# A change to a kernel

A Trainium2 kernel in raw Bass. Each change is traced through the code before it is run; then its result is given, and at the end why.

## The inputs

From the reference program:

~~~python
kernel_name = 'mk_gnn_resnorm_d4_gnn_r64_590b6a'
~~~

The reference program's inputs, by name, type and shape:

~~~text
x: float32 [50000, 256]
src: int32 [25000]
dst: int32 [25000]
edge_type_16: int32 [25000]
edge_type_24: int32 [25000]
edge_weight: float32 [25000]
L0_gnn_W: float32 [256, 512]
L0_gnn_gamma: float32 [256]
L0_gnn_beta: float32 [256]
L1_gnn_W1: float32 [16, 64, 4, 4]
L1_gnn_root1: float32 [256, 256]
L1_gnn_bias1: float32 [256]
L1_gnn_W2: float32 [16, 64, 4, 4]
L1_gnn_root2: float32 [256, 256]
L1_gnn_bias2: float32 [256]
L2_gnn_relation_emb: float32 [24, 256]
L2_gnn_fc_w: float32 [256, 512]
L2_gnn_fc_b: float32 [256]
L3_gnn_W1: float32 [256, 256]
L3_gnn_b1: float32 [256]
L3_gnn_W2: float32 [256, 256]
L3_gnn_b2: float32 [256]
~~~

## The kernel

This version passes the check below. Parts that the changes do not touch are left out, as marked.

~~~python
from contextlib import ExitStack
import numpy as np
import concourse.bass as bass
from concourse import mybir
F32 = mybir.dt.float32
BF16 = mybir.dt.bfloat16
F16 = mybir.dt.float16
I32 = mybir.dt.int32
ALU = mybir.AluOpType
ACT = mybir.ActivationFunctionType
AX = mybir.AxisListType
P = 128
# ... lines 13 to 15 left out
RING = 8
# ... lines 17 to 21 left out
ITEMS = ITEM_CHUNKS * P
R1, R2 = 16, 24
GROUP = 32
K3 = 3 * GROUP
EPS = 1e-5
FAR = 1 << 20
assert EP * EC == N_EDGES and max(R1, R2) < GROUP
OTHER, NODE, KIND, WEIGHT = range(4)
LOAD, STORE, LAST = range(3)
class Graph:
    def __init__(self, sb, name):
        self.meta = sb(f"{name}_meta", [P, ITEMS, 4], F32)
# ... lines 34 to 62 left out
def row_of(eng, graph, field, item):
    return eng.value_load(graph.table[0:1, field, bass.ds(item, 1)], min_val=0, max_val=ALL_ROWS - P)
def load_groups(eng, graph):
    return eng.value_load(graph.groups[0:1, 0:1], min_val=1, max_val=-(-MAX_ITEMS // RING))
def move_tiles(sp, graph, s, tiles, source, result, target, later=(), lead=0):
# ... lines 68 to 70 left out
    def rows_of(n, field, first_item):
        sp.load(regs[n], graph.table[0:1, field, bass.ds(first_item, RING)])
        return [sp.snap(r, min_val=0, max_val=ALL_ROWS - P) for r in regs[n]]
    def load(stream, row, slot, used=None):
# ... lines 75 to 77 left out
        sp.dma_start(buffer[:, slot, :], origin[bass.ds(row, P), :]).then_inc(loaded[slot], 16)
# ... lines 79 to 92 left out
    with sp.Fori(0, groups) as g:
        rows = rows_of("store", STORE, g * RING)
        next_rows = {n: rows_of(n, LOAD, (g + 1) * RING + n) for n in leads}
        for k in range(RING):
# ... lines 97 to 102 left out
            sp.dma_start(target[bass.ds(rows[k], P), :], result[:, k, :]).then_inc(s["stored"][k], 16)
# ... lines 104 to 112 left out
def gather_rows(pool, graph, s, index, gathered, source, extra=0, more=None):
# ... lines 114 to 122 left out
    def gather(item, slot):
        pool.tensor_copy(index[:, slot, :], graph.meta[:, bass.ds(item, 1), OTHER].bitcast(I32))\
# ... lines 125 to 127 left out
        pool.indirect_dma_start(gathered[:, slot, 0:D], None, source[0:N_NODES, :],
                                bass.IndirectOffsetOnAxis(ap=index[:, slot, :], axis=0),
# ... lines 130 to 169 left out
class Constants:
    def __init__(self, sb):
        self.iota16 = sb("iota16", [P, TILES + 1], F16)
# ... lines 173 to 184 left out
        self.before = sb("before", [P, P], BF16)
        self.not_before = sb("not_before", [P, P], BF16)
def make_constants(nc, c):
    with Phase(nc, "const") as ph:
        made, numbered, spared = ph.sem("made"), ph.sem("numbered"), ph.sem("spared")
        with nc.Block() as block:
            @block.vector
            def _(dve):
# ... lines 193 to 195 left out
                chain.step(dve.tensor_scalar(c.spare[:], c.spare_i[:], float(P), float(ROWS), ALU.mult, ALU.add))
            @block.gpsimd
            def _(pool):
                chain = Chain(pool, made)
                loose = dict(allow_small_or_imprecise_dtypes=True, channel_multiplier=0)
                pool.iota(c.iota16[:], [[1, TILES + 1]], 0, **loose)
                pool.iota(c.iota[:], [[1, TILES + 1]], 0, **loose)
                pool.iota(c.iota_kind[:], [[0, 3], [1, GROUP]], 0, **loose)
# ... lines 204 to 207 left out
                for t in (c.ident, c.ident_b, c.before, c.zeros_b, c.zero_row):
# ... lines 209 to 211 left out
                for t in (c.ident, c.ident_b):
                    chain.step(pool.affine_select(out=t[:], in_=t[:], compare_op=ALU.not_equal, fill=1.0, base=0,
                                                  pattern=[[-1, P]], channel_multiplier=1))
                chain.step(pool.affine_select(out=c.before[:], in_=c.before[:], compare_op=ALU.is_ge, fill=1.0,
# ... lines 216 to 218 left out
def sort_edges(nc, c, arrays, graphs, item_records):
    src, dst, kind16, kind24, weight = arrays
    HALF = RING // 2
    with Phase(nc, "sort") as ph:
# ... lines 223 to 247 left out
        with nc.Block() as block:
            @block.sync
            def _(sp):
# ... lines 251 to 254 left out
                for o in range(2):
                    sp.dma_start(item_records[o].rearrange("(p i) f -> p i f", p=P), graphs[o].meta[:])\
# ... lines 257 to 259 left out
            def _(dve):
# ... lines 261 to 263 left out
                for o in range(2):
# ... lines 265 to 268 left out
                    dve.tensor_copy(rec[:, o, :, NODE], local_i[:, o, :])
                dve.tensor_copy(rec[:, 1, :, KIND], raw[:, 2, :])
                dve.tensor_copy(rec[:, 0, :, KIND], raw[:, 3, :])
# ... lines 272 to 275 left out
                def make(column, k, sem):
                    for o in range(2):
                        a = dve.snap(column + o * (EC + 1)) if not isinstance(column, int) else column + o * (EC + 1)
                        dve.tensor_scalar(onehot[0:EP, o, k, :], c.iota16[0:EP, :], flat(bucket)[:, bass.ds(a, 1)], None,
                                          ALU.is_equal).then_inc(sem, 1)
                with dve.Fori(0, EC // RING) as g:
                    for k in range(RING):
                        dve.wait_ge(s_hist, (g * RING + k) * 2 + 2)
                        make(g * RING + k, k, s_hot)
                dve.wait_ge(s_hist, 2 * (EC + RING))
                for o in range(2):
                    b = graphs[o].buckets
                    chain.step(dve.tensor_scalar(b["int"][:], hist[o][:], float(P - 1), None, ALU.add))
                    chain.step(dve.tensor_single_scalar(b["int2"][:], b["int"][:], 7, op=ALU.logical_shift_right))
                    chain.step(dve.tensor_scalar(b["count"][:], b["int2"][:], 1.0, None, ALU.max))
                    chain.step(dve.tensor_tensor_scan(b["end"][:], c.ones_row[:], b["count"][:], 0.0, ALU.mult, ALU.add))
# ... lines 292 to 294 left out
                make(0, 0, s_hot2)
                with dve.Fori(0, EC // RING) as g:
                    for half in range(2):
                        step = g * 2 + half
                        for q in range(HALF):
                            k = half * HALF + q
                            column = g * RING + k
                            make(column + 1, (k + 1) % RING, s_hot2)
                            for o in range(2):
                                a = dve.snap(column + o * (EC + 1))
                                dve.wait_ge(s_rank, column * 2 + (o + 1))
                                dve.scalar_tensor_tensor(junk[0:EP, o, :], c.iota[0:EP, :], flat(bucket)[:, bass.ds(a, 1)],
                                                         rank[o][0:EP, :], ALU.is_equal, ALU.mult,
# ... lines 308 to 316 left out
                        dve.scalar_tensor_tensor(place[:, half], lane_i[:, half], float(ITEMS), item_i[:, half],
                                                 ALU.mult, ALU.add).then_inc(s_placed, 1)
            @block.scalar
            def _(act):
                act.wait_ge(s_rec, 1)
                with act.Fori(0, EC // RING) as g:
                    for half in range(2):
# ... lines 324 to 326 left out
                        act.copy(slot_rec[:, half], rec[:, :, bass.ds(column, HALF), :]).then_inc(s_staged, 1)
            @block.tensor
            def _(pe):
# ... lines 330 to 344 left out
                with pe.Fori(0, EC // RING) as g:
                    for k in range(RING):
                        column = g * RING + k
                        for o in range(2):
                            pe.wait_ge(s_hot2, column * 2 + (o + 1))
                            pe.matmul(rank[o][0:EP, :], c.before[0:EP, 0:EP], onehot[0:EP, o, k, :], start=False,
# ... lines 351 to 356 left out
            def _(pool):
                for g in graphs:
                    pool.memset(g.meta[:, :, KIND:], 0.0).then_inc(s_empty, 1)
                    pool.memset(g.meta[:, :, NODE], -1.0)
                    pool.memset(g.meta[:, :, OTHER].bitcast(I32), FAR).then_inc(s_empty, 1)
# ... lines 362 to 364 left out
                def scatter(step, half):
# ... lines 366 to 369 left out
                    for q in range(HALF):
                        for o in range(2):
                            pool.indirect_dma_start(item_records[o][:],
                                                    bass.IndirectOffsetOnAxis(ap=place[:, half, o, q:q + 1], axis=0),
                                                    slot_rec[:, half, o, q, :], None).then_inc(s_out[half], 16)
                def free(half, lap):
                    pool.wait_ge(s_out[half], lap * out_per_half)
# ... lines 377 to 386 left out
def make_items(nc, c, graphs, item_records, item_rows):
    with Phase(nc, "items") as ph:
# ... lines 389 to 399 left out
        with nc.Block() as block:
            @block.vector
            def _(dve):
                chain = Chain(dve, s_v)
                for o in range(2):
                    b = graphs[o].buckets
                    n = TILES
                    for q in range(ITEM_CHUNKS):
                        item = c.item_id[:, q:q + 1]
                        chain.step(dve.tensor_scalar(junk[:, 0:n], b["end"][:, 0:n], item, 0.0, ALU.is_le, ALU.add,
                                                     accum_out=tile_id[:, o, q:q + 1]))
                        for what, out in (("base", base), ("end", end)):
                            chain.step(dve.scalar_tensor_tensor(junk[:, 0:n], c.iota[:, 0:n], tile_id[:, o, q:q + 1],
                                                                b[what][:, 0:n], ALU.is_equal, ALU.mult,
# ... lines 414 to 416 left out
                    chain.step(dve.tensor_scalar(v[:, KEEP, :], tmp[:], 0.0, None, ALU.not_equal))
                    chain.step(dve.tensor_scalar(v[:, LOAD, :], tile_id[:, o, :], float(TILES - 1), float(P), ALU.min, ALU.mult))
                    chain.step(dve.tensor_scalar(v[:, LAST, :], end[:], -1.0, 0.0, ALU.add, ALU.max))
                    chain.step(dve.tensor_tensor(tmp[:], end[:], c.item_id[:], ALU.subtract))
                    chain.step(dve.tensor_scalar(tmp[:], tmp[:], 1.0, None, ALU.is_equal))
                    chain.step(dve.tensor_tensor(tmp2[:], v[:, LOAD, :], c.spare[:], ALU.subtract))
                    chain.step(dve.tensor_tensor(tmp2[:], tmp2[:], tmp[:], ALU.mult))
                    chain.step(dve.tensor_tensor(v[:, STORE, :], tmp2[:], c.spare[:], ALU.add))
                    chain.step(dve.tensor_copy(ints[:, o, :, :], v[:, 0:3, :]))
                    chain.step(dve.tensor_scalar(gi[:, o:o + 1], b["end"][:, n - 1:n], float(RING - 1), None, ALU.add))
# ... lines 427 to 430 left out
            def _(sp):
                for o in range(2):
                    sp.dma_start(graphs[o].meta[:], item_records[o].rearrange("(p i) f -> p i f", p=P)).then_inc(s_in, 16)
# ... lines 434 to 447 left out
def pass_wait(eng, s, sem, value):
    eng.wait_ge(sem, value)
    eng.sem_inc(s["passed"], 1)
def one_hot(dve, c, graph, out, item, weight, sem):
    dve.tensor_scalar(out, c.iota[:, 0:P], graph.meta[:, bass.ds(item, 1), NODE],
                      weight, ALU.is_equal, ALU.mult).then_inc(sem, 1)
class Pair:
    def __init__(self, group, n):
# ... lines 456 to 458 left out
        self.lap = group + n // PAIRS
        self.both = slice(self.slot, self.slot + 2)
    def each(self):
        return [(self.item + q, self.slot + q) for q in range(2)]
# ... lines 463 to 466 left out
def run_pairs(eng, graph, steps):
    groups = load_groups(eng, graph)
    for n in range(-max(ahead for _, ahead in steps), 0):
        for step, ahead in steps:
            if n + ahead >= 0:
                step(Pair(0, n + ahead))
    with eng.Fori(0, groups) as g:
        for n in range(PAIRS):
            for step, ahead in steps:
                step(Pair(g, n + ahead))
class Norm:
# ... lines 478 to 497 left out
    def invert(self, dve, pair):
# ... lines 499 to 504 left out
    def apply(self, act, s, pair, result, values, scale=None):
        pass_wait(act, s, self.shifted, pair.number + 1)
        for _, k in pair.each():
            act.wait_ge(s["stored"][k], (pair.lap + 1) * 16)
            act.activation(result[:, k, :], values[:, k, :], ACT.Identity,
                           scale=(self.scale if scale is None else scale)[:, k:k + 1], bias=self.bias[:, k:k + 1]).then_inc(s["out_ready"], 1)
def mean_layer(nc, c, graph, w, gamma, beta, eps, x_in, x_out):
    with Phase(nc, "l0") as ph:
# ... lines 513 to 521 left out
        for k in ("turned", "made", "a_done", "acc", "xt", "b_done", "products", "scaled", "shifted", "summed"):
            s[k] = ph.sem(k)
        inner, outer = Norm(ph, "inner", eps), Norm(ph, "outer", eps)
        with nc.Block() as block:
# ... lines 526 to 532 left out
            def _(dve):
                def make(pair):
                    for j, k in pair.each():
                        one_hot(dve, c, graph, hot[:, k, :], j, graph.meta[:, bass.ds(j, 1), WEIGHT], s["made"])
                def accumulate(pair):
                    for j, k in pair.each():
                        pass_wait(dve, s, s["a_done"], j + 1)
                        dve.wait_ge(s["acc"], j + 1)
                        dve.scalar_tensor_tensor(agg_t[:, k, :], agg_t[:, (k - 1) % RING, :],
                                                 graph.keep[:, bass.ds(j, 1)], ps_a[k % 2], ALU.mult, ALU.add)\
                            .then_inc(s["acc"], 1)
                        one_hot(dve, c, graph, hot[:, (k + 2) % RING, :], j + 2, graph.meta[:, bass.ds(j + 2, 1), WEIGHT],
                                s["made"])
# ... lines 546 to 548 left out
                def combine(pair):
                    for j, k in pair.each():
                        dve.scalar_tensor_tensor(scaled[:, k, :], products[:, k, :], inner.minus_mean[:, k:k + 1],
                                                 gamma[:], ALU.add, ALU.mult).then_inc(s["scaled"], 1)
                    pair.wait(dve, inner.scaled)
                    for j, k in pair.each():
                        dve.wait_ge(s["scaled"], j + 1)
                        dve.scalar_tensor_tensor(shifted[:, k, :], scaled[:, k, :], inner.scale[:, k:k + 1], beta[:],
                                                 ALU.mult, ALU.add).then_inc(s["shifted"], 1)
                    for j, k in pair.each():
                        dve.wait_ge(s["shifted"], j + 1)
                        dve.scalar_tensor_tensor(summed[:, k, :], shifted[:, k, :], 0.0, x[:, k, :], ALU.max, ALU.add,
# ... lines 561 to 568 left out
                make(Pair(0, 0))
                run_pairs(dve, graph, ((lambda p: inner.invert(dve, p), 1), (centre_inner, 2), (combine, 1),
                                       (lambda p: outer.invert(dve, p), 0), (lambda p: outer.shift(dve, p), 0),
# ... lines 572 to 587 left out
            def _(pe):
                def gather_sum(pair):
                    for j, k in pair.each():
                        pe.wait_ge(s["in_g"][k], (pair.lap + 1) * 16)
                        pe.wait_ge(s["made"], j + 1)
# ... lines 593 to 596 left out
                def turn(pair):
                    for j, k in pair.each():
                        pe.wait_ge(s["in_x"][k], (pair.lap + 1) * 16)
# ... lines 600 to 612 left out
def count_edges(nc, c, graph, node_rows):
    HALF = RING // 2
    with Phase(nc, "count") as ph:
        hot = ph.sb("hot", [P, RING, P], BF16)
        kind = ph.sb("kind", [P, RING, R1], BF16)
# ... lines 618 to 627 left out
        s = {k: ph.sem(k) for k in ("made", "counted", "taken", "zeroed", "passed", "turned", "named", "named_out",
                                    "summed", "hot_t", "kind2", "looked", "own", "shared", "chain", "last")}
        row_in = [ph.sem(f"row{h}") for h in range(2)]
        with nc.Block() as block:
            @block.sync
            def _(sp):
# ... lines 634 to 640 left out
                with sp.Fori(0, (groups + 1) // 2) as pair:
                    for h in range(2):
                        first = sp.snap((pair + 1) * 2 * RING + h * RING, min_val=0, max_val=ITEMS - RING)
                        sp.wait_ge(s["hot_t"], pair * 2 + (h + 1))
                        sp.dma_start(row[:, h], node_rows[bass.ds(first, RING), :].partition_broadcast(P))\
# ... lines 646 to 650 left out
            def _(dve):
                def kinds(out, item, n):
                    return dve.tensor_tensor(out, graph.meta[:, bass.ds(item, n), KIND].unsqueeze(2).broadcast_to([P, n, R1]),
                                             c.iota[:, 0:R1].unsqueeze(1).broadcast_to([P, n, R1]), ALU.is_equal)
                def make(item, half):
                    for q in range(HALF):
                        dve.tensor_scalar(hot[:, half * HALF + q, :], c.iota16[:, 0:P],
                                          graph.meta[:, bass.ds(item + q, 1), NODE], None, ALU.is_equal)
                    kinds(kind[:, half * HALF:(half + 1) * HALF, :], item, HALF).then_inc(s["made"], 1)
# ... lines 660 to 662 left out
                make(0, 0)
                make(HALF, 1)
                with dve.Fori(0, groups) as g:
                    for half in range(2):
                        pass_wait(dve, s, s["counted"], g * 2 + half + 1)
                        make((g + 1) * RING + half * HALF, half)
# ... lines 669 to 671 left out
                for r in range(R1):
                    last = dve.tensor_tensor_scan(total[:, r, :], graph.keep[:], window[:, r, :], 0.0, ALU.mult, ALU.add)
                last.then_inc(s["summed"], 1)
                def look(j, g, h, lap):
                    dve.wait_ge(row_in[h], (lap + 1) * 16)
                    dve.sem_inc(s["passed"], 1)
                    dve.tensor_scalar(hot_t[:, h], row[:, h], c.item_id[:, 0:1], None, ALU.is_equal).then_inc(s["hot_t"], 1)
                    kinds(kind2[:, h], j, RING).then_inc(s["kind2"], 1)
                def take(j, g, h):
# ... lines 681 to 683 left out
                    pass_wait(dve, s, s["own"], g + 1)
                    dve.tensor_reduce(graph.share[:, bass.ds(j, RING)], own[:, h], AX.X, ALU.add).then_inc(s["shared"], 1)
# ... lines 686 to 699 left out
            def _(act):
# ... lines 701 to 706 left out
                with act.Fori(0, groups) as g:
                    for half in range(2):
                        pass_wait(act, s, s["counted"], g * 2 + half + 1)
                        act.copy(window[:, :, bass.ds(g * RING + half * HALF, HALF)],
                                 ps_c[half].rearrange("p (k r) -> p r k", r=R1)).then_inc(s["taken"], 1)
            @block.tensor
            def _(pe):
                for q in range(ITEM_CHUNKS):
                    if q:
                        pe.wait_ge(s["named"], q)
                    pe.transpose(ps_n, graph.meta[:, q * P:(q + 1) * P, NODE], c.ident[:]).then_inc(s["turned"], 1)
                groups = load_groups(pe, graph)
                with pe.Fori(0, groups) as g:
                    for half in range(2):
                        pe.wait_ge(s["made"], g * 2 + half + 1)
                        pe.wait_ge(s["taken"], g * 2 + half + 1)
                        for q in range(HALF):
                            k = half * HALF + q
                            last = pe.matmul(ps_c[half][:, q * R1:(q + 1) * R1], hot[:, k, :], kind[:, k, :],
# ... lines 726 to 729 left out
                with pe.Fori(0, (groups + 1) // 2) as pair:
                    for h in range(2):
                        g = pair * 2 + h
                        pe.load(regs, graph.table[0:1, LAST, bass.ds(g * RING, RING)])
                        pass_wait(pe, s, s["hot_t"], g + 1)
                        for k in range(RING):
                            item = pe.snap(regs[k], min_val=0, max_val=ITEMS - 1)
                            last = pe.matmul(ps_e[h][:, k * R1:(k + 1) * R1], hot_t[:, h, k, :],
                                             total[:, :, bass.ds(item, 1)].rearrange("p r k -> p (r k)"), start=True, stop=True)
                        last.then_inc(s["looked"], 1)
def relation_layer(nc, c, graph, name, root, table, bias, eps, x_in, x_out, residual=None):
    with Phase(nc, name) as ph:
# ... lines 742 to 746 left out
        kind = ph.sb("kind", [P, RING, K3], BF16)
        first = ph.sb("first", [P, RING], F32)
# ... lines 749 to 760 left out
        with nc.Block() as block:
# ... lines 762 to 766 left out
            def _(pool):
                def add_bias(pair):
                    for j, k in pair.each():
                        pool.wait_ge(s["stored"][k], (pair.lap + 1) * 16)
                        pool.sem_inc(s["passed"], 1)
                        if residual is None:
                            pool.wait_ge(s["total"], j + 2)
                            pool.sem_inc(s["passed"], 1)
                            pool.tensor_tensor(biased[:, k, :], total[:, k, :], bias[:], ALU.add).then_inc(s["biased"], 1)
                        else:
                            pool.wait_ge(s["in_res"][k], (pair.lap + 1) * 16)
                            pool.sem_inc(s["passed"], 1)
                            pool.tensor_tensor(biased[:, k, :], res[:, k, :], bias[:], ALU.add).then_inc(s["res_done"], 1)
                gather_rows(pool, graph, s, index, gathered, x_in, more=(add_bias, 0 if residual is None else 3))
            @block.vector
            def _(dve):
                def make_kind(pair):
                    dve.tensor_scalar(first[:, pair.both], graph.keep[:, bass.ds(pair.item, 2)], -1.0, 1.0, ALU.mult, ALU.add)
                    for j, k in pair.each():
                        dve.tensor_scalar(kind[:, k, :], c.iota_kind[:], graph.meta[:, bass.ds(j, 1), KIND], None,
                                          ALU.is_equal).then_inc(s["made_kind"], 1)
                def make_hot(pair):
                    for j, k in pair.each():
                        one_hot(dve, c, graph, hot[:, k, :], j, graph.share[:, bass.ds(j, 1)], s["made_hot"])
                def multiply(pair):
                    if not isinstance(pair.number, int) or pair.number > 0:
                        pass_wait(dve, s, s["message"], pair.item)
                    for j, k in pair.each():
                        dve.wait_ge(s["in_g"][k], (pair.lap + 1) * 16)
# ... lines 796 to 800 left out
                def add_parts(pair):
                    for j, k in pair.each():
                        dve.wait_ge(s["multiplied"], j + 1)
                        dve.tensor_tensor(message[:, k % 4], part[:, k % 2, 0:2, :], part[:, k % 2, 2:4, :], ALU.add)\
                            .then_inc(s["message"], 1)
                def add_up(pair):
                    pass_wait(dve, s, s["b_done"], pair.number + 1)
                    for j, k in pair.each():
                        dve.wait_ge(s["total"], j + 1)
                        dve.scalar_tensor_tensor(total[:, k, :], total[:, (k - 1) % RING, :],
                                                 graph.keep[:, bass.ds(j, 1)], ps_b[k // 2 % 2][:, k % 2, :],
                                                 ALU.mult, ALU.add).then_inc(s["total"], 1)
                def add_residual(pair):
                    pass_wait(dve, s, s["res_done"], pair.item + 2)
                    for j, k in pair.each():
                        dve.wait_ge(s["total"], j + 2)
                        dve.scalar_tensor_tensor(summed[:, k, :], total[:, k, :], 1.0, biased[:, k, :], ALU.mult, ALU.add,
# ... lines 818 to 825 left out
                if residual is None:
                    run_pairs(dve, graph, ((add_up, 1), (multiply, 3), (make_hot, 3), (add_parts, 3), (make_kind, 6)))
                else:
                    run_pairs(dve, graph, ((add_up, 1), (multiply, 3), (add_residual, 1), (make_hot, 3), (add_parts, 3),
                                           (lambda p: norm.invert(dve, p), 0), (make_kind, 6),
                                           (lambda p: norm.shift(dve, p), 0), (centre, 1)))
            @block.scalar
            def _(act):
                def evacuate(pair):
# ... lines 835 to 837 left out
                    for j, k in pair.each():
                        act.activation(x_t[:, k, :], ps_x[:, k % 2, :], ACT.Copy, scale=first[:, k:k + 1])\
                            .then_inc(s["xt"], 1)
                def relu(pair):
                    for j, k in pair.each():
                        act.wait_ge(s["stored"][k], (pair.lap + 1) * 16)
# ... lines 844 to 851 left out
            def _(pe):
                def turn(pair):
                    if not isinstance(pair.number, int) or pair.number > 0:
                        pe.wait_ge(s["xt"], pair.item)
                    for j, k in pair.each():
                        pe.wait_ge(s["made_kind"], j + 1)
                        pe.transpose(ps_k[0:K3, k % 2 * P:(k % 2 + 1) * P], kind[:, k, :], c.ident_b[:])
                        pe.wait_ge(s["in_x"][k], (pair.lap + 1) * 16)
# ... lines 860 to 882 left out
def interaction_layer(nc, c, graph, w1, w2, bias, eps, x_in, x_out):
    with Phase(nc, "l3") as ph:
# ... lines 885 to 896 left out
        for k in ("made", "turned", "a_done", "acc", "xt", "mix", "b_done", "biased", "leaky", "squared", "rooted",
# ... lines 898 to 900 left out
        with nc.Block() as block:
# ... lines 902 to 908 left out
            def _(dve):
                def make(pair):
                    for j, k in pair.each():
                        one_hot(dve, c, graph, hot[:, k, :], j, graph.meta[:, bass.ds(j, 1), WEIGHT], s["made"])
                def accumulate(pair):
                    for j, k in pair.each():
                        pass_wait(dve, s, s["a_done"], j + 1)
                        dve.wait_ge(s["acc"], j + 1)
                        dve.scalar_tensor_tensor(agg_t[:, k, :], agg_t[:, (k - 1) % RING, :],
                                                 graph.keep[:, bass.ds(j, 1)], ps_a[k % 2], ALU.mult, ALU.add)\
                            .then_inc(s["acc"], 1)
                        one_hot(dve, c, graph, hot[:, (k + 2) % RING, :], j + 2, graph.meta[:, bass.ds(j + 2, 1), WEIGHT],
                                s["made"])
                def mix(pair):
                    pair.wait_items(dve, s["xt"])
                    for j, k in pair.each():
                        dve.wait_ge(s["acc"], j + 2)
                        dve.scalar_tensor_tensor(mix_t[:, k, :], x_t[:, k, :], 1.0, agg_t[:, k, :], ALU.add, ALU.mult)\
                            .then_inc(s["mix"], 1)
                def activate(pair):
                    for j, k in pair.each():
                        dve.wait_ge(s["b_done"], j + 1)
                        dve.tensor_tensor(biased[:, k, :], ps_b[k % 4], bias[:], ALU.add).then_inc(s["biased"], 1)
# ... lines 932 to 935 left out
                def guard(pair):
# ... lines 937 to 939 left out
                def invert(pair):
                    pair.wait(dve, s["guarded"])
                    dve.reciprocal(inverse[:, pair.both], guarded[:, pair.both]).then_inc(s["inverted"], 1)
                def add(pair):
                    pair.wait(dve, s["inverted"])
                    for j, k in pair.each():
                        dve.scalar_tensor_tensor(summed[:, k, :], leaky[:, k, :], inverse[:, k:k + 1], x[:, k, :],
                                                 ALU.mult, ALU.add, accum_out=norm.sum[:, k:k + 1]).then_inc(s["summed"], 1)
# ... lines 948 to 954 left out
                make(Pair(0, 0))
                run_pairs(dve, graph, ((guard, 1), (mix, 3), (invert, 1), (activate, 2), (add, 1),
                                       (lambda p: norm.invert(dve, p), 0), (lambda p: norm.shift(dve, p), 0),
                                       (accumulate, 5), (centre, 1)))
            @block.scalar
            def _(act):
# ... lines 961 to 964 left out
                def measure(pair):
# ... lines 966 to 971 left out
                run_pairs(act, graph, ((lambda p: norm.spread(act, p, summed), 0), (measure, 2), (evacuate, 4),
                                       (lambda p: norm.apply(act, s, p, result, summed), 0)))
            @block.tensor
            def _(pe):
                def gather_sum(pair):
                    for j, k in pair.each():
                        pe.wait_ge(s["in_g"][k], (pair.lap + 1) * 16)
                        pe.wait_ge(s["made"], j + 1)
# ... lines 980 to 983 left out
                def turn(pair):
                    for j, k in pair.each():
                        pe.wait_ge(s["in_x"][k], (pair.lap + 1) * 16)
# ... lines 987 to 1001 left out
MASK = -1e30
# ... lines 1003 to 1005 left out
class InverseRoot:
    def __init__(self, ph, name):
        self.v, self.log, self.y, self.a, self.b, self.root = (
            ph.sb(f"{name}_{k}", [P, RING], F32) for k in ("v", "log", "y", "a", "b", "root"))
        self.have_v, self.logged, self.first, self.s_a, self.s_b, self.done = (
            ph.sem(f"{name}_{k}") for k in ("have_v", "logged", "first", "s_a", "s_b", "done"))
    def guess(self, act, shift, pair):
# ... lines 1013 to 1015 left out
        act.activation(self.y[:, pair.both], self.log[:, pair.both], ACT.Exp, scale=-0.5, bias=shift[:])\
            .then_inc(self.first, 1)
    def square(self, dve, pair):
        pair.wait(dve, self.first)
        dve.tensor_tensor(self.a[:, pair.both], self.y[:, pair.both], self.y[:, pair.both], ALU.mult).then_inc(self.s_a, 1)
    def weigh(self, dve, pair):
        pair.wait(dve, self.s_a)
        dve.scalar_tensor_tensor(self.b[:, pair.both], self.a[:, pair.both], -0.5, self.v[:, pair.both], ALU.mult, ALU.mult)\
            .then_inc(self.s_b, 1)
    def improve(self, dve, pair):
        pair.wait(dve, self.s_b)
        dve.scalar_tensor_tensor(self.root[:, pair.both], self.b[:, pair.both], 1.5, self.y[:, pair.both], ALU.add, ALU.mult)\
            .then_inc(self.done, 1)
def attention_hop(nc, c, graph, name, head_w, tail_w, shift, x_in, x_out, residual=None):
    last_hop = residual is not None
    r = 2 if last_hop else 0
    Q = 4
    with Phase(nc, name) as ph:
        x, x_again, agg, y, result = (ph.sb(k, [P, RING, D], F32) for k in ("x", "x_again", "agg", "y", "result"))
        res, summed = (ph.sb(k, [P, RING, D], F32) for k in ("res", "summed")) if last_hop else (None, None)
        gathered = ph.sb("gathered", [P, RING, D + 1], F32)
        index = ph.sb("index", [P, RING, 1], I32)
        kind = ph.sb("kind", [P, RING, GROUP], F32)
        mask = ph.sb("mask", [P, RING, P], BF16)
        kind_t = ph.sb("kind_t", [GROUP, RING, P], F32)
        x_t = ph.sb("x_t", [P, Q, D], F32)
        head_t = ph.sb("head_t", [GROUP, Q, P], F32)
# ... lines 1043 to 1047 left out
        top, top_leaky, minus_max, scale_old, fresh, denom, guarded, inverse, total_sq, sums = (
            ph.sb(k, [P, RING], F32) for k in ("top", "top_leaky", "minus_max", "scale_old", "fresh", "denom", "guarded",
# ... lines 1050 to 1059 left out
        ps_g = ph.ps("g", [P, 2, D])
        s = ring_sems(ph, "turned", "agg_done", last_hop)
        for k in ("made", "turned", "evacuated", "projected", "ht", "tail", "diag", "e_done", "fifth", "minus", "top",
                  "leaky", "old", "mm", "expo", "t_done", "expo_t", "agg_done", "c1", "c2", "den", "agg", "guarded",
                  "inverted", "y", "squared", "summed"):
            s[k] = ph.sem(k)
        in_again = [ph.sem(f"in_again{k}") for k in range(RING)]
        inv = InverseRoot(ph, "inv")
        if last_hop:
            norm, inv2 = Norm(ph, "norm", None), InverseRoot(ph, "inv2")
        with nc.Block() as block:
            @block.sync
            def _(sp):
                later = [(x_again, x_in, in_again, s["y"], 0)]
                if last_hop:
                    later.append((res, residual, s["in_res"], s["summed"], 0))
                move_tiles(sp, graph, s, x, x_in, result, x_out, later, lead=8 + 2 * r)
            @block.gpsimd
            def _(pool):
# ... lines 1079 to 1090 stand in the diff
                        dve.wait_ge(s["in_g"][k], (pair.lap + 1) * 16)
                        dve.sem_inc(s["passed"], 1)
                        dve.tensor_tensor_reduce(out=junk[:, k % 2], in0=gathered[:, k, :], in1=ps_w[k % 2][:, 0:D + 1],
                                                 scale=1.0, scalar=0.0, op0=ALU.mult, op1=ALU.add,
                                                 accum_out=tail[:, k:k + 1]).then_inc(s["tail"], 1)
                def diagonal(pair):
                    for j, k in pair.each():
                        dve.wait_ge(s["tail"], j + 1)
                        dve.tensor_scalar(diag[:, k % Q, :], c.ident[:], tail[:, k:k + 1], None, ALU.mult)\
                            .then_inc(s["diag"], 1)
                def maximum(pair):
                    q = slice(pair.slot % Q, pair.slot % Q + 2)
                    scores = ps_e[pair.slot // 2 % 2][:, 0:2, :]
                    pair.wait(dve, s["fifth"])
                    dve.tensor_reduce(top[:, pair.both], scores, AX.X, ALU.max).then_inc(s["top"], 1)
                    dve.scalar_tensor_tensor(minus[:, q, 0:P], scores, -1.0, fifth[:, q, :], ALU.mult, ALU.min)\
                        .then_inc(s["minus"], 1)
                    pair.wait(dve, s["top"])
                    dve.scalar_tensor_tensor(top_leaky[:, pair.both], top[:, pair.both], 0.2, top[:, pair.both], ALU.mult,
                                             ALU.max).then_inc(s["leaky"], 1)
                def old_maximum(j, k):
                    pass_wait(dve, s, s["mm"], j + 1)
                    dve.scalar_tensor_tensor(minus[:, k % Q, P:P + 1], minus_max[:, (k - 1) % RING:(k - 1) % RING + 1],
                                             graph.keep[:, bass.ds(j, 1)], restart[:, bass.ds(j, 1)], ALU.mult, ALU.add)\
                        .then_inc(s["old"], 1)
                def new_maximum(pair, j, k):
                    pass_wait(dve, s, s["leaky"], pair.number + 1)
                    dve.wait_ge(s["old"], j + 1)
                    dve.scalar_tensor_tensor(minus_max[:, k:k + 1], top_leaky[:, k:k + 1], -1.0, minus[:, k % Q, P:P + 1],
                                             ALU.mult, ALU.min).then_inc(s["mm"], 1)
                def rescale(pair):
                    corr = expo[:, pair.both, P]
                    pair.wait_items(dve, s["expo"])
# ... lines 1124 to 1139 stand in the diff
                        .then_inc(s["guarded"], 1)
                def invert(pair):
                    pair.wait(dve, s["guarded"])
                    dve.reciprocal(inverse[:, pair.both], guarded[:, pair.both]).then_inc(s["inverted"], 1)
# ... lines 1144 to 1150 stand in the diff
                def have_square(pair):
                    pair.wait_items(dve, s["squared"])
                    dve.tensor_scalar(inv.v[:, pair.both], total_sq[:, pair.both], TINY, None, ALU.max).then_inc(inv.have_v, 1)
                def add_residual(pair):
                    pass_wait(dve, s, inv.done, pair.number + 1)
                    for j, k in pair.each():
                        dve.wait_ge(s["in_res"][k], (pair.lap + 1) * 16)
                        dve.scalar_tensor_tensor(summed[:, k, :], y[:, k, :], inv.root[:, k:k + 1], res[:, k, :],
                                                 ALU.mult, ALU.add, accum_out=norm.sum[:, k:k + 1]).then_inc(s["summed"], 1)
                def centre(pair):
                    pair.wait_items(dve, s["summed"])
                    norm.centre(dve, pair)
                def have_variance(pair):
                    pair.wait_items(dve, norm.squared)
                    dve.tensor_scalar(inv2.v[:, pair.both], norm.squares[:, pair.both], 1.0 / D, EPS, ALU.mult, ALU.add)\
                        .then_inc(inv2.have_v, 1)
                def shift_bias(pair):
                    pair.wait(dve, inv2.done)
                    dve.tensor_tensor(norm.bias[:, pair.both], norm.minus_mean[:, pair.both], inv2.root[:, pair.both],
                                      ALU.mult).then_inc(norm.shifted, 1)
                for buffer in (agg, denom, minus_max):
                    dve.memset(buffer[:], 0.0)
                dve.tensor_scalar(restart[:], graph.keep[:], FLOOR, -FLOOR, ALU.mult, ALU.add).then_inc(s["zeroed"], 1)
                dve.memset(result[:], 0.0).then_inc(s["zeroed"], 1)
                dve.wait_ge(s["zeroed"], 2)
                dve.sem_inc(s["mm"], 1)
                dve.sem_inc(s["agg"], 1)
                first, second = (lambda pair: pair.each()[0]), (lambda pair: pair.each()[1])
# ... lines 1179 to 1194 stand in the diff
                def exponentials(pair):
                    for j, k in pair.each():
                        act.wait_ge(s["mm"], j + 2)
                        act.activation(expo[:, k, :], minus[:, k % Q, :], ACT.Exp, scale=-1.0,
                                       bias=minus_max[:, k:k + 1], accum_out=sums[:, k:k + 1]).then_inc(s["expo"], 1)
                def leak(pair):
                    q = slice(pair.slot % Q, pair.slot % Q + 2)
                    pair.wait(act, s["e_done"])
                    act.activation(fifth[:, q, :], ps_e[pair.slot // 2 % 2][:, 0:2, :], ACT.Copy, scale=-0.2)\
                        .then_inc(s["fifth"], 1)
                def measure(pair):
                    for j, k in pair.each():
                        act.wait_ge(s["y"], j + 1)
                        act.activation(squares[:, k % 2, :], y[:, k, :], ACT.Square, accum_out=total_sq[:, k:k + 1])\
                            .then_inc(s["squared"], 1)
                def turned_exponentials(pair):
                    q = slice(pair.slot % Q, pair.slot % Q + 2)
                    pair.wait(act, s["t_done"])
                    act.copy(expo_t[:, q, :], ps_t[:, 0:2, :]).then_inc(s["expo_t"], 1)
                def heads(pair):
                    q = slice(pair.slot % Q, pair.slot % Q + 2)
                    pair.wait(act, s["projected"])
                    act.copy(head_t[0:R2, q, :], ps_kh[0:R2, 1]).then_inc(s["ht"], 1)
                def evacuate(pair):
                    q = slice(pair.slot % Q, pair.slot % Q + 2)
                    pair.wait_items(act, s["turned"])
                    act.copy(x_t[:, q, :], ps_x[:])
                    act.copy(kind_t[:, pair.both, :], ps_kh[0:GROUP, 0]).then_inc(s["evacuated"], 1)
                def scale_rows(pair):
                    pass_wait(act, s, inv.done, pair.number + 1)
                    for _, k in pair.each():
                        act.wait_ge(s["stored"][k], (pair.lap + 1) * 16)
# ... lines 1227 to 1238 stand in the diff
                def turn(pair):
                    dynamic = not isinstance(pair.number, int)
                    if dynamic or pair.number > 0:
                        pe.wait_ge(s["evacuated"], pair.number)
                    if dynamic or pair.number > 1:
                        pe.wait_ge(s["ht"], pair.number - 1)
                    for j, k in pair.each():
                        pe.wait_ge(s["made"], j + 1)
                        pe.transpose(ps_kh[0:GROUP, 0, k % 2, :], kind[:, k, :], c.ident[:])
                        pe.wait_ge(s["in_x"][k], (pair.lap + 1) * 16)
                        for f in range(2):
                            last = pe.transpose(ps_x[:, k % 2, f * P:(f + 1) * P], x[:, k, f * P:(f + 1) * P], c.ident[:])
                        last.then_inc(s["turned"], 1)
                def project(pair):
                    q = slice(pair.slot % Q, pair.slot % Q + 2)
# ... lines 1254 to 1263 left out
                def scores(pair):
                    pair.wait(pe, s["ht"])
                    for j, k in pair.each():
                        out = ps_e[k // 2 % 2][:, k % 2, :]
                        pe.matmul(out, mask[:, k, :], c.ident_b[:], start=True, stop=False)
# ... lines 1269 to 1277 left out
                def aggregate(pair):
                    pair.wait(pe, s["expo_t"])
                    pe.wait_ge(s["agg"], pair.item + 1)
                    for j, k in pair.each():
                        pe.wait_ge(s["in_g"][k], (pair.lap + 1) * 16)
                        pe.matmul(ps_g[:, k % 2, :], expo_t[:, k % Q, :], gathered[:, k, 0:D], start=True, stop=True)\
# ... lines 1284 to 1286 left out
class Weights:
    def __init__(self, sb):
# ... lines 1289 to 1293 left out
        self.head = sb("head_w", [P, 2, GROUP], F32)
        self.tail = sb("tail_w", [GROUP, D + 1], F32)
# ... lines 1296 to 1299 left out
def load_weights(nc, c, w, a):
    with Phase(nc, "weights") as ph:
# ... lines 1302 to 1310 left out
        with nc.Block() as block:
            @block.sync
            def _(sp):
# ... lines 1314 to 1334 left out
                for k in range(2):
                    for part in range(3):
                        sp.dma_start(full[k][part * GROUP:part * GROUP + R1, :], a[f"L1_gnn_W{k + 1}"]).then_inc(s_in, 16)
# ... lines 1338 to 1341 left out
            def _(dve):
# ... lines 1343 to 1348 left out
                for k in range(2):
                    source = full[k]
                    for part in range(3):
                        rows = slice(part * GROUP, (part + 1) * GROUP)
# ... lines 1353 to 1356 left out
                chain.step(dve.tensor_tensor(w.l3_bias[:], w.l3_bias[:], bias2[:], ALU.add))
                dve.wait_ge(s_fc, 1)
                for f in range(2):
                    chain.step(dve.tensor_copy(w.head[:, f, 0:R2], ps_h[:, f * GROUP:f * GROUP + R2]))
                chain.step(dve.tensor_copy(w.tail[0:R2, :], ps_t[0:R2, 0:D + 1]))
            @block.tensor
            def _(pe):
                pe.wait_ge(s_in, 20 * 16)
                for f in range(2):
                    for b in range(2):
                        pe.matmul(ps_h[:, f * GROUP:f * GROUP + R2], fc[:, b, f * P:(f + 1) * P], rel[:, b, :],
# ... lines 1368 to 1411 left out
def kernel(**inputs):
# ... lines 1413 to 1416 left out
    aps = {k[3:]: nc.dram_tensor(k, v.shape, mybir.dt.from_np(v.dtype), kind="ExternalInput").ap()
           for k, v in arrays.items()}
    out = nc.dram_tensor("out", (ALL_ROWS, D), F32, kind="ExternalOutput").ap()
# ... lines 1420 to 1422 left out
~~~

## The check

Each version is built for the chip and then run in the instruction-level simulator with its race detector on. The run must end, and the outputs must be finite and agree with the reference within bounds. A version can fail by a data race, a semaphore race, a deadlock, NaN or inf, wrong values, a read of memory that it has not written, or a refusal by the build. The simulator fills memory that was never written with NaN and refuses most reads of bytes that still belong to an earlier tile.

## Change 1, to the kernel above

~~~diff
--- before.py
+++ after.py
@@ -1079,12 +1079,11 @@
                 gather_rows(pool, graph, s, index, gathered, x_in, extra=2 * r + 2)
             @block.vector
             def _(dve):
-                def make(pair):
-                    for j, k in pair.each():
-                        dve.tensor_scalar(kind[:, k, :], c.iota16[:, 0:GROUP], graph.meta[:, bass.ds(j, 1), KIND], None,
-                                          ALU.is_equal)
-                        dve.tensor_scalar(mask[:, k, :], c.iota16[:, 0:P], graph.meta[:, bass.ds(j, 1), NODE], MASK,
-                                          ALU.not_equal, ALU.mult).then_inc(s["made"], 1)
+                def make(j, k):
+                    dve.tensor_scalar(kind[:, k, :], c.iota16[:, 0:GROUP], graph.meta[:, bass.ds(j, 1), KIND], None,
+                                      ALU.is_equal)
+                    dve.tensor_scalar(mask[:, k, :], c.iota16[:, 0:P], graph.meta[:, bass.ds(j, 1), NODE], MASK,
+                                      ALU.not_equal, ALU.mult).then_inc(s["made"], 1)
                 def score(pair):
                     pass_wait(dve, s, s["projected"], pair.number + 1)
                     for j, k in pair.each():
@@ -1124,16 +1123,18 @@
                     dve.tensor_tensor(scale_old[:, pair.both], corr, graph.keep[:, bass.ds(pair.item, 2)], ALU.mult)\
                         .then_inc(s["c1"], 1)
                     dve.tensor_tensor(fresh[:, pair.both], sums[:, pair.both], corr, ALU.subtract).then_inc(s["c2"], 1)
-                def add_up(pair):
+                def ready_to_add(pair):
                     pass_wait(dve, s, s["c2"], pair.number + 1)
                     pass_wait(dve, s, s["agg_done"], pair.item + 2)
                     for j, k in pair.each():
-                        before = (k - 1) % RING
-                        pass_wait(dve, s, s["agg"], j + 1)
-                        dve.scalar_tensor_tensor(denom[:, k:k + 1], denom[:, before:before + 1], scale_old[:, k:k + 1],
-                                                 fresh[:, k:k + 1], ALU.mult, ALU.add).then_inc(s["den"], 1)
-                        dve.scalar_tensor_tensor(agg[:, k, :], agg[:, before, :], scale_old[:, k:k + 1],
-                                                 ps_g[:, k % 2, :], ALU.mult, ALU.add).then_inc(s["agg"], 1)
+                        pass_wait(dve, s, in_again[k], (pair.lap + 1) * 16)
+                def add_up(j, k):
+                    before = (k - 1) % RING
+                    pass_wait(dve, s, s["agg"], j + 1)
+                    dve.scalar_tensor_tensor(denom[:, k:k + 1], denom[:, before:before + 1], scale_old[:, k:k + 1],
+                                             fresh[:, k:k + 1], ALU.mult, ALU.add).then_inc(s["den"], 1)
+                    dve.scalar_tensor_tensor(agg[:, k, :], agg[:, before, :], scale_old[:, k:k + 1],
+                                             ps_g[:, k % 2, :], ALU.mult, ALU.add).then_inc(s["agg"], 1)
                 def guard(pair):
                     pair.wait_items(dve, s["den"])
                     dve.tensor_scalar(guarded[:, pair.both], denom[:, pair.both], 1e-30, None, ALU.max)\
@@ -1144,7 +1145,6 @@
                 def add_self(pair):
                     pass_wait(dve, s, s["inverted"], pair.number + 1)
                     for j, k in pair.each():
-                        pass_wait(dve, s, in_again[k], (pair.lap + 1) * 16)
                         dve.wait_ge(s["agg"], j + 2)
                         dve.scalar_tensor_tensor(y[:, k, :], agg[:, k, :], inverse[:, k:k + 1], x_again[:, k, :], ALU.mult,
                                                  ALU.add).then_inc(s["y"], 1)
@@ -1179,16 +1179,17 @@
                 steps = [(lambda p: inv2.square(dve, p), 0)] if last_hop else []
                 steps += [(lambda p: inv.square(dve, p), r), (rescale, r + 2)]
                 steps += [(lambda p: inv2.weigh(dve, p), 0)] if last_hop else []
-                steps += [(lambda p: inv.weigh(dve, p), r), (maximum, r + 4), (lambda p: old_maximum(*first(p)), r + 4)]
+                steps += [(lambda p: inv.weigh(dve, p), r), (score, r + 5)]
                 steps += [(lambda p: inv2.improve(dve, p), 0)] if last_hop else []
-                steps += [(lambda p: inv.improve(dve, p), r), (score, r + 5), (lambda p: new_maximum(p, *first(p)), r + 4),
-                          (diagonal, r + 5), (lambda p: old_maximum(*second(p)), r + 4)]
+                steps += [(lambda p: inv.improve(dve, p), r), (diagonal, r + 5)]
                 steps += [(shift_bias, 0), (add_residual, r)] if last_hop else []
-                steps += [(have_square, r + 1), (lambda p: new_maximum(p, *second(p)), r + 4)]
-                steps += [(have_variance, r - 1)] if last_hop else []
-                steps += [(make, r + 8), (add_up, r + 2), (guard, r + 2)]
+                steps += [(have_square, r + 1)] + ([(have_variance, r - 1)] if last_hop else [])
+                steps += [(ready_to_add, r + 2), (lambda p: add_up(*first(p)), r + 2), (lambda p: make(*first(p)), r + 8),
+                          (lambda p: add_up(*second(p)), r + 2), (lambda p: make(*second(p)), r + 8), (guard, r + 2),
+                          (maximum, r + 4), (invert, r + 2), (lambda p: old_maximum(*first(p)), r + 4), (add_self, r + 2),
+                          (lambda p: new_maximum(p, *first(p)), r + 4)]
                 steps += [(centre, r)] if last_hop else []
-                steps += [(invert, r + 2), (add_self, r + 2)]
+                steps += [(lambda p: old_maximum(*second(p)), r + 4), (lambda p: new_maximum(p, *second(p)), r + 4)]
                 run_pairs(dve, graph, steps)
             @block.scalar
             def _(act):
@@ -1227,12 +1228,13 @@
                         act.activation(result[:, k, :], y[:, k, :], ACT.Copy, scale=inv.root[:, k:k + 1])\
                             .then_inc(s["out_ready"], 1)
                 act.preload_act_table_set("natural_log_exp_and_others")
-                steps = [(exponentials, r + 3), (leak, r + 4), (measure, r + 1)]
+                steps = [(leak, r + 4), (measure, r + 1)]
                 steps += [(lambda p: norm.square(act, p, summed), r - 1)] if last_hop else []
                 steps += [(turned_exponentials, r + 3), (lambda p: inv.guess(act, shift, p), r + 1)]
                 steps += [(lambda p: inv2.guess(act, shift, p), r - 1)] if last_hop else []
                 steps += [(heads, r + 6), (evacuate, r + 7)]
                 steps += [(lambda p: norm.apply(act, s, p, result, summed, inv2.root), 0)] if last_hop else [(scale_rows, 0)]
+                steps += [(exponentials, r + 4)]
                 run_pairs(act, graph, steps)
             @block.tensor
             def _(pe):
~~~

### Trace

1. Hunks in order.
- DVE `make` becomes per-item and still writes `kind` and `mask` (8 slots) and increments `made`.
- `add_up` splits into `ready_to_add` (waits `c2`, `agg_done`, and now `in_again[k]`) and a per-item `add_up` touching `denom`, `agg`, `ps_g`, `den` and `agg`.
- `add_self` loses its `in_again` wait.
- The DVE step list is reordered: `score`, `diagonal`, `have_square` and `have_variance` come before the additions, the two `make` calls alternate with the two `add_up` calls, and the maximum chain ends the list. All aheads stay the same.
- ACT `exponentials` moves from first at r+3 to last at r+4; it touches `minus`, `minus_max`, `expo`, `sums` and `expo`'s semaphore.

2. ACT list, r = 0. The old trip n begins with `exponentials`(n+3), then `leak`(n+4). The new trip n-1 ends with `exponentials`((n-1)+4) = n+3, and trip n begins with `leak`(n+4). So the stream is the same, rotated. In the prologue, old pair 0 ran first in trip -3; new pair 0 runs last in trip -4, which is the same place. With N trips, the last old pair is N+2 and the last new pair is N+3. That extra pair waits `act.wait_ge(s["mm"], j + 2)` for pair N+3, and DVE's last trip computes `new_maximum` for N-1+4 = N+3. For its second item j = 2N+7 the wait is 2N+9. The increments are 1 from the preset `dve.sem_inc(s["mm"], 1)` plus 2(N+4) = 2N+8, which gives 2N+9. Met exactly.

3. Buffers of the extra pair. `minus` for N+3 is written by `maximum`(N+3), and `leak`(N+3) runs in ACT's last trip, so `fifth` exists. `expo` slots of N+3 last held N-1. DVE `rescale`(N-1) ran in trip N-3, ahead of the `mm` increments for N+3. The transposes of N-1 precede `pair.wait(act, s["t_done"])` in an earlier `turned_exponentials`. `sums` goes with `rescale`. Closed.

4. `minus` and `fifth` hold Q = 4 slots, two pairs. Does `maximum`(n+4) overwrite `minus` of n+2 while ACT reads it? It first does `pair.wait(dve, s["fifth"])`, met by `leak`(n+4), which ACT issues after `exponentials`(n+3). The Trainium skill (PSUM) states that the ScalarE queue is strict FIFO. In the other direction, `leak`(n+4) overwrites `fifth` of n+2. ACT has by then waited for `mm` of pair n+3, issued after `maximum`(n+2). Unchanged by the rotation; closed.

5. Per-item maximum order: `maximum`, `old_maximum`(first), `new_maximum`(first), `old_maximum`(second), `new_maximum`(second). With j = 8, old waits mm ≥ 9, new waits old ≥ 9 and makes mm 10; j = 9 then waits 10. Every producer of these counts is earlier in the same trip or at the end of the previous one. Closed.

6. Additions. `ready_to_add` for pair n+2 waits `c2`, from `rescale`(n+2) earlier in the trip. First item j waits agg ≥ j+1, second waits j+2 after the first's increment. `guard` follows both and waits `den`; `invert` waits `guarded`; `add_self` waits `inverted` and agg ≥ j+2. Closed.

7. `in_again`. Could the earlier wait close a cycle? The x_again load for pair n+2 reuses the slots of n-2 and is gated on `s["y"]`. Those `y` increments came from `add_self`(n-2) in trip n-4. SP's store of pair n-2 needs `scale_rows`(n-2), which needs `improve`(n-2), done in trip n-2. Neither depends on `add_up`(n+2). The read of `x_again` in `add_self`(n+2) follows the waits on the same queue. Closed.

8. Does anything needed for `agg_done`(n+2) now sit behind it on DVE? `aggregate`(n+2) needs `expo_t`(n+2), from ACT trip n-1, and `agg` through pair n+1, from DVE trip n-1. ACT's trip n needs have_v(n+1) in `guess`; `have_square`(n+1) is still before `ready_to_add`. For r = 2, `have_variance` is before it too, and it waits only on ACT's `norm.square`, fed by `centre` in the previous trip. `score` and `diagonal`(n+5) are also before it.

9. What moved behind it is `make`(n+8) and the maximum chain of n+4 (`maximum`, `old_maximum` and `new_maximum`). PE `turn`(n+8) waits `made`. If PE placed turn(n+8) ahead of aggregate(n+2) in one trip, a cycle would follow: DVE waits agg_done, PE waits made. The PE step list is left out, so this cannot be decided. The printed lines show no such order.

10. `mask` reuse. `make`(n+8) writes the slots of pair n+4, which PE reads in `pe.matmul(out, mask[:, k, :], c.ident_b[:], ...)` within `scores`(n+4). Before, `maximum`(n+4) came first and its wait on `fifth` proved those scores finished. Now the latest maximum before `make`(n+8) is n+3. Which wait replaces it? `ready_to_add` waits agg_done(n+2), a PE increment. The skill's tensor-engine page says matmuls start and complete in program order, so the wait covers scores(n+4) if PE issues those before aggregate(n+2).

11. Placement of scores from the printed lines: diagonal(n+4) is DVE trip n-1 and ht(n+4) is ACT trip n-2. `leak`(n+4) heads ACT's trip n, which suits scores at r+5, in PE trip n-1. aggregate at r+2 would then be in PE trip n, after them. With aggregate at r+3 the order within a trip decides. The list is omitted; most plausible placements close it.

12. Other slots that relied on `maximum`(n+4) coming first. `diagonal`(n+5) overwrites `diag` of n+3; maximum(n+3) in trip n-1 waited fifth(n+3), hence e_done(n+3). Closed. `scores`(n+6) reuses the `ps_e` of n+4 and must see diag(n+6), DVE trip n+1, after maximum(n+4), only before the matmul that reads `diag`; its `mask` matmul writes `ps_e` ahead of that, so an earlier PE wait has to cover the overwrite. Likely closed. `kind` of n+4: projected(n+4) and the whole turn(n+4) are long past. Closed. `tail` written by score(n+5) replaces n+1, long consumed by `diagonal`(n+1).

13. Operands: no new operand form. `make` and `add_up` keep their instructions, and `first`/`second` return (item, slot) tuples unpacked by `*`. They are defined before the step list and no old caller of the pair form remains.

14. Weighing. All counts and every ring with printed accesses close. The riskiest access is the earlier `mask` write in `make`, resting on `pass_wait(dve, s, s["agg_done"], pair.item + 2)` and PE program order; the related cycle of step 9 is the second risk. Both depend on an omitted list, and nothing printed makes either occur. The forecast is a pass with real uncertainty.

Verdict before the run: it passes the check (chance of passing: 62 in 100).

### Result

The version failed with a data race.

~~~text
RaceCondition: Single-core race (core 0)
WRITE(l2a_mask) without proper synchronization with prior op READ(l2a_mask) which is PE instruction #12428, but this WRITE is only synchronized with PE instructions through #12427.
Prior Instruction I-8356 :  PE Matmult wait:S[l2a_ht]>=1 out=[dt.float32@l2a_ps_e0_set:[[512, 128], [1, 128]]] in=[dt.bfloat16@ident_b_set:[[128, 128], [1, 128]], dt.bfloat16@l2a_mask_set:[[1024, 128], [1, 128]]] start_tensor_calc=True stop_tensor_calc=False tile_size=(128, 128) tile_position=(0, 0) 
Current Instruction I-7310 : DVE TensorScalarPtr out=[dt.bfloat16@l2a_mask_set:[[1024, 128], [1, 128]]] in=[dt.float16@iota16_set:[[392, 128], [1, 128]], dt.float32@by_src_meta_set+33:[[2560, 128], [4, 1]], -1000000000000000000000000000000] op0=AluOpType.not_equal reverse0=False op1=AluOpType.mult reverse1=False apply_transpose=False is_tensor_scalar_addr=False is_scalar_tensor_tensor=False is_tensor_tensor_scan=False negate_second_output=False  update:S[l2a_made]++1
~~~

## Trying a fix

Step 10 names this `l2a_mask` reuse, but its `agg_done` substitute is absent in the prologue: `wait:S[l2a_ht]>=1` marks scores of pair 0, PE #12428, while `make` of pair 4 runs at n = -4 before any `ready_to_add`. DVE knows PE only through #12427; `make` needs `e_done` itself.

~~~diff
--- before.py
+++ after.py
@@ -1080,4 +1080,7 @@
             @block.vector
             def _(dve):
+                def free_mask(pair):
+                    if not isinstance(pair.number, int) or pair.number > 3:
+                        pass_wait(dve, s, s["e_done"], pair.number - 3)
                 def make(j, k):
                     dve.tensor_scalar(kind[:, k, :], c.iota16[:, 0:GROUP], graph.meta[:, bass.ds(j, 1), KIND], None,
@@ -1185,5 +1188,6 @@
                 steps += [(shift_bias, 0), (add_residual, r)] if last_hop else []
                 steps += [(have_square, r + 1)] + ([(have_variance, r - 1)] if last_hop else [])
-                steps += [(ready_to_add, r + 2), (lambda p: add_up(*first(p)), r + 2), (lambda p: make(*first(p)), r + 8),
+                steps += [(ready_to_add, r + 2), (lambda p: add_up(*first(p)), r + 2), (free_mask, r + 8),
+                          (lambda p: make(*first(p)), r + 8),
                           (lambda p: add_up(*second(p)), r + 2), (lambda p: make(*second(p)), r + 8), (guard, r + 2),
                           (maximum, r + 4), (invert, r + 2), (lambda p: old_maximum(*first(p)), r + 4), (add_self, r + 2),
~~~

Pair p reuses the mask of p-4, whose scores bring `e_done` to p-3, so both item writes are covered, in the prologue too. The old order waited for `fifth`, and hence `e_done`, of p-4 before `make`, so this wait alone closes no new cycle. The left-out PE list may still put `turn` of n+8 before `aggregate` of n+2, a deadlock the race would have hidden. A pass is likelier than not. Chance of passing: 82 in 100.

The patched version passed the check.

The run confirms that the `e_done` wait closes the race and that no deadlock follows in the check; the patched version was not run on a chip. It cures the fault and keeps the new step order, but `make` can no longer overtake the scores. "absent in the prologue" is too wide: `ready_to_add` runs at n = -2 and -1 when r = 0. The count `pair.number - 3` rests on left-out `pair.wait` and PE lines.

## Why change 1 failed

The rule is that a write to a reused slot needs an order after its last read on the other engine; the race detector's message states it.

In the passing kernel `maximum` preceded `make` in the list and ran in the same first reusing trip. Its `pair.wait(dve, s["fifth"])` is met by `leak`, which waits `e_done`. The change put `maximum` behind both `make` calls. The patch waits for `e_done` directly.

On a chip PE and DVE are independent, and the Trainium skill's overview calls unsynchronised access to the same memory a real hazard. The mask could be overwritten before PE reads it, although timing may often hide it; not run.

The trace in hindsight. Step 10 found the right buffer, pair and lost wait, then closed them with "`ready_to_add` waits agg_done(n+2), a PE increment". That was examined only for a general n. `run_pairs` prints `for n in range(-max(ahead for _, ahead in steps), 0)` and the guard `if n + ahead >= 0`. With r = 0, pair 5 at n = -3 lacks the wait as well as pair 4; `ready_to_add` first runs at n = -2. Those trips written out would have shown that the substitute wait is missing there, whatever PE's list is. What remains before the write is `score`'s wait on `projected`, and whether that covers the scores depends on the omitted PE order; the message shows that it did not.

Step 11's "most plausible placements close it" was a guess about the steady state and could not settle the prologue. Step 14 rested its pass on both, and its "every ring with printed accesses close" is false for `mask`.

The cycle raised in step 9 did not appear: the patched version also keeps `make` behind `ready_to_add` and runs to the end.

To carry over. When a reordering makes another step's wait protect a reused ring slot, list the prologue trips in which each step is skipped. From the first trip that reuses a slot on, some wait that covers the slot's last read on the other engine must come before the write.
